# A change to a kernel

A Trainium2 kernel in raw Bass. Each change is traced through the code before it is run; then its result is given, and at the end why.

## The inputs

From the reference program:

~~~python
kernel_name = 'mk_seq_preln_d2_jaxref_r4_c357a1'
~~~

The reference program's inputs, by name, type and shape:

~~~text
L0_attn_x: float32 [4, 1024, 256]
L0_attn_Wp: float32 [256, 256]
L0_attn_bp: float32 [256]
L0_attn_Wq: float32 [256, 256]
L0_attn_bq: float32 [256]
L0_attn_Wk: float32 [256, 256]
L0_attn_bk: float32 [256]
L0_attn_Wv: float32 [256, 256]
L0_attn_bv: float32 [256]
L0_attn_Wo: float32 [256, 256]
L0_attn_bo: float32 [256]
L0_ffn_router_w: float32 [256, 8]
L0_ffn_router_b: float32 [8]
L0_ffn_expert_up: float32 [8, 1024, 256]
L0_ffn_expert_down: float32 [8, 256, 1024]
L1_attn_Wq: float32 [1024, 256]
L1_attn_Wk: float32 [1024, 256]
L1_attn_Wv: float32 [1024, 256]
L1_attn_Wa: float32 [1024, 256]
L1_attn_ba: float32 [1024]
L1_attn_Wb: float32 [16, 256]
L1_attn_bb: float32 [16]
L1_attn_Wg: float32 [16, 256]
L1_attn_bg: float32 [16]
L1_attn_WaR: float32 [1024, 256]
L1_attn_baR: float32 [1024]
L1_attn_Wo: float32 [256, 1024]
L1_attn_ln_w: float32 [256]
L1_attn_ln_b: float32 [256]
L1_ffn_w_gate: float32 [704, 256]
L1_ffn_w_up: float32 [704, 256]
L1_ffn_w_down: float32 [256, 704]
~~~

## The kernel

This version passes the check below. Parts that the changes do not touch are left out, as marked.

~~~python
from contextlib import ExitStack
import numpy as np
import concourse.bass as bass
from concourse import mybir
ALU = mybir.AluOpType
ACT = mybir.ActivationFunctionType
F32 = mybir.dt.float32
BF16 = mybir.dt.bfloat16
U32 = mybir.dt.uint32
AX = mybir.AxisListType.X
P = 128
D = 256
KD = D // P
LN_EPS = 1e-5
class Chain:
    def __init__(self, eng, sem, per_trip=0):
        self.eng, self.sem, self.base, self.per_trip, self.n, self.trip = eng, sem, 0, per_trip, 0, None
    def enter(self, trip, per_trip):
        self.base += self.n
        self.n, self.trip, self.per_trip = 0, trip, per_trip
    def leave(self, trips):
        assert self.n == self.per_trip, (self.n, self.per_trip)
        self.base += trips * self.per_trip
        self.n, self.trip = 0, None
    def link(self, ins, apart=False):
        self.n += 1
        ins.then_inc(self.sem, 1)
        at = self.base + self.n
        at = at if self.trip is None else self.trip * self.per_trip + at
        if apart and self.trip is not None:
            wait_apart(self.eng, self.sem, at)
        else:
            self.eng.wait_ge(self.sem, at)
# ... lines 34 to 36 left out
class Scope:
    def __init__(self, nc, stack, tag):
        self.nc, self.stack, self.tag = nc, stack, tag
    def sb(self, name, shape, dt=F32):
        return self.stack.enter_context(self.nc.sbuf_tensor(f"{self.tag}_{name}", shape, dt))
    def psum(self, name, cols=512):
        return self.stack.enter_context(self.nc.psum_tensor(f"{self.tag}_{name}", [P, cols], F32))
    def sem(self, name):
        return self.stack.enter_context(self.nc.semaphore(f"{self.tag}_{name}"))
def rows(ap2, n):
    return ap2.partition_broadcast(P)
def local_attention(nc, x_in, consts, w, x_out, B, S, H):
    DH = D // H
    NT = S // P
    SW = S + 2
    TRIPS = NT * B // 2
    UN = 4
    TRIPS2 = NT * B // UN
    scale = DH ** -0.5
    with ExitStack() as stack:
        m = Scope(nc, stack, "la")
        ident = m.sb("ident", [P, P])
        mhalf = m.sb("mhalf", [P, 1])
# ... lines 60 to 64 left out
        st = m.sb("st", [P, 2, 6]); mv = m.sb("mv", [P, 2, 2]); ve = m.sb("ve", [P, 2, 1]); rstd = m.sb("rstd", [P, 2, 1])
# ... lines 66 to 73 left out
        loaded = m.sem("loaded"); x_loaded = [m.sem(f"x_loaded{i}") for i in range(2)]
        var_ready = m.sem("var_ready"); rstd_ready = m.sem("rstd_ready"); z_ready = m.sem("z_ready")
        zT_psum = m.sem("zT_psum"); zT_ready = m.sem("zT_ready"); xp_psum = m.sem("xp_psum"); xp_ready = m.sem("xp_ready")
# ... lines 77 to 85 left out
        def _(sp):
# ... lines 87 to 109 left out
        def _(pool):
# ... lines 111 to 116 left out
        def _(dve):
# ... lines 118 to 155 left out
            def result(i, u):
                dve.wait_ge(proj_psum, i * UN + (u + 1))
                dve.wait_ge(stored[u], i * 16)
                nc.vector.tensor_tensor(y[:, u, :], ps_o[u % 2][:, 0:D], xb[:, u, :], ALU.add).then_inc(y_ready, 1)
# ... lines 160 to 165 left out
        def _(act):
            act.wait_ge(loaded, 16 * LOADS)
            with act.Fori(0, B) as b:
                with act.Fori(0, NT // 2) as i:
                    for u in range(2):
                        n = b * NT + i * 2 + u
                        act.wait_ge(zT_psum, n + 1)
                        nc.scalar.copy(zT[:, u], ps_t[u][:, 0:D].rearrange("p (k t) -> p k t", k=KD)).then_inc(zT_ready, 1)
# ... lines 174 to 177 left out
            act.wait_ge(xp_ready, KD * NT * B)
            by_batch = xpT[:].rearrange("p k (b s) -> p k b s", b=B)
            nc.scalar.copy(by_batch[:, :, :, 0:1], by_batch[:, :, :, S:S + 1]).then_inc(halo_ready, 1)
            nc.scalar.copy(by_batch[:, :, :, S + 1:S + 2], by_batch[:, :, :, 1:2]).then_inc(halo_ready, 1)
            act.wait_ge(halo_ready, 2)
            def copy_qkv(t, u):
                act.wait_ge(kv_used, t * UN)
                for j in range(4):
                    act.wait_ge(qkv_psum, t * (4 * UN) + (4 * u + j + 1))
                    dst, src = (qraw[:, u, :], ps_q[:, 0:D]) if j == 0 else (kv[:, u, j - 1, :], ps_kv[j - 1][:])
                    nc.scalar.copy(dst, src).then_inc(kv_copied, 1)
# ... lines 189 to 191 left out
            def copy_oT(t, u):
                act.wait_ge(oT_psum, t * UN + (u + 1))
                nc.scalar.copy(oT[:, u], ps_t[u % 2][:, 0:D].rearrange("p (k t) -> p k t", k=KD)).then_inc(oT_ready, 1)
            with act.Fori(0, B) as b:
                with act.Fori(0, NT // UN) as i:
                    t = b * (NT // UN) + i
                    act.wait_ge(qkv_psum, t * (4 * UN))
                    for u in range(UN):
                        nc.scalar.copy(win[:, u], xpT[:, :, bass.ds(b * SW + i * (UN * P) + u * P, P + 2)]).then_inc(win_ready, 1)
# ... lines 201 to 204 left out
        def _(pe):
            pe.wait_ge(loaded, 16 * LOADS)
            with pe.Fori(0, TRIPS) as t:
                for u in range(2):
                    n = t * 2 + u
                    pe.wait_ge(z_ready, n + 1)
                    for k in range(KD):
                        ins = nc.tensor.transpose(ps_t[u][:, k * P:(k + 1) * P], z[:, u, k * P:(k + 1) * P], ident[:])
                    ins.then_inc(zT_psum, 1)
                    pe.wait_ge(zT_ready, n + 1)
# ... lines 215 to 220 left out
            pe.wait_ge(xp_ready, KD * NT * B)
# ... lines 222 to 229 left out
            def output(t, u):
# ... lines 231 to 235 left out
                pe.wait_ge(y_ready, t * UN + max(u - 1, 0))
# ... lines 237 to 242 left out
def mixture_of_experts(nc, x_in, consts, w, x_out, T, E, F):
    TT = 512
    ST = TT // P
    TRIPS = T // TT
    FB = F // P
    UPS = 3
    with ExitStack() as stack:
        m = Scope(nc, stack, "moe")
        ident = m.sb("ident", [P, P]); mhalf = m.sb("mhalf", [P, 1]); iota = m.sb("iota", [P, E])
# ... lines 252 to 254 left out
        st = m.sb("st", [P, ST, 6]); mv = m.sb("mv", [P, ST, 2]); ve = m.sb("ve", [P, ST]); rstd = m.sb("rstd", [P, ST])
# ... lines 256 to 262 left out
        loaded = m.sem("loaded"); w_loaded = [m.sem(f"w_loaded{e}") for e in range(E)]
        x_loaded = [m.sem(f"x_loaded{b}") for b in range(2)]; var_ready = m.sem("var_ready"); rstd_ready = m.sem("rstd_ready"); z_ready = m.sem("z_ready")
        zT_psum = m.sem("zT_psum"); zT_ready = m.sem("zT_ready"); logit_psum = m.sem("logit_psum"); shifted = m.sem("shifted")
        exp_ready = m.sem("exp_ready"); chain = m.sem("chain"); up_psum = m.sem("up_psum"); h_ready = m.sem("h_ready")
        down_psum = m.sem("down_psum"); added = m.sem("added"); stored = [m.sem(f"stored{b}") for b in range(2)]
# ... lines 268 to 277 left out
        def _(sp):
            for dst, src in ((ident[:], consts["ident"]), (mhalf[:], consts["mhalf"]), (iota[:], consts["iota8"].partition_broadcast(P)),
                             (rw[:], w["router_w"].rearrange("(k p) n -> p k n", p=P)), (rb[:], w["router_b"].partition_broadcast(P))):
                sp.dma_start(dst, src).then_inc(loaded, 16)
            def load_x(i, b):
                sp.dma_start(acc[:, b], x_in[bass.ds(i * TT, TT), :].rearrange("(s p) d -> p s d", p=P)).then_inc(x_loaded[b], 16)
            load_x(0, 0)
            for e in range(E):
                sp.dma_start(up[:, e], w["upT"][e].rearrange("(k p) f -> p k f", p=P)).then_inc(w_loaded[e], 16)
                sp.dma_start(down[:, e], w["downT"][e].rearrange("(k p) f -> p k f", p=P)).then_inc(w_loaded[e], 16)
            def tile(i, b, trip, last):
                if not last:
                    sp.wait_ge(stored[1 - b], (trip + b) * 16)
                    load_x(i + 1, 1 - b)
                sp.wait_ge(added, (i + 1) * (E * ST))
                sp.dma_start(x_out[bass.ds(i * TT, TT), :].rearrange("(s p) d -> p s d", p=P), acc[:, b]).then_inc(stored[b], 16)
            every_tile(sp, tile)
            for b in range(2):
                sp.wait_ge(stored[b], 16 * (TRIPS // 2))
        @block.gpsimd
        def _(pool):
            pool.wait_ge(loaded, 16 * LOADS)
            with pool.Fori(0, TRIPS) as i:
                pool.wait_ge(var_ready, i + 1)
                nc.gpsimd.tensor_tensor(rstd[:], ve[:], mhalf[:].to_broadcast([P, ST]), ALU.pow).then_inc(rstd_ready, 1)
        @block.vector
        def _(dve):
            c = Chain(dve, chain)
            dve.wait_ge(loaded, 16 * LOADS)
            def norm(i, b, trip):
                dve.wait_ge(x_loaded[b], trip * 16 + 16)
                for s in range(ST):
                    ins = nc.vector.bn_stats(st[:, s, :], acc[:, b, s, :])
                c.link(ins, apart=True)
                for s in range(ST):
                    ins = nc.vector.bn_aggr(mv[:, s, :], st[:, s, :])
                c.link(ins)
                nc.vector.tensor_scalar(ve[:], mv[:, :, 1], LN_EPS, None, ALU.add).then_inc(var_ready, 1)
                dve.wait_ge(rstd_ready, i + 1)
                for s in range(ST):
                    nc.vector.tensor_scalar(z[:, s, :], acc[:, b, s, :], mv[:, s, 0:1], rstd[:, s:s + 1], ALU.subtract, ALU.mult).then_inc(z_ready, 1)
            def shift(i):
# ... lines 320 to 323 left out
                nc.vector.tensor_tensor(lm[:], lg[:], sm[:].unsqueeze(2).to_broadcast([P, ST, E]), ALU.subtract).then_inc(shifted, 1)
# ... lines 325 to 338 left out
            def tile(i, b, trip, last):
                for e in range(E):
# ... lines 341 to 347 left out
                    for s in range(ST):
# ... lines 349 to 351 left out
                        nc.vector.scalar_tensor_tensor(acc[:, b, s, :], ps_dn[s][:, 0:D], comb[:, b, s, e:e + 1], acc[:, b, s, :],
                                                       ALU.mult, ALU.add).then_inc(added, 1)
# ... lines 354 to 364 left out
        def _(act):
            def copy_zT(i, b):
                for k in range(KD):
                    act.wait_ge(zT_psum, i * KD + (k + 1))
                    nc.scalar.copy(zT[:, b, k, :], ps_t[:]).then_inc(zT_ready, 1)
# ... lines 370 to 372 left out
            def tile(i, b, trip, last):
                for e in range(E):
# ... lines 375 to 380 left out
                    for f in range(FB):
                        act.wait_ge(up_psum, i * (E * FB) + (e * FB + f + 1))
                        nc.scalar.activation(hT[e % 2][:, f, :], ps_up[(e * FB + f) % UPS][:], ACT.Gelu).then_inc(h_ready, 1)
# ... lines 384 to 387 left out
        def _(pe):
            pe.wait_ge(loaded, 16 * LOADS)
            def up_products(i, b, e):
                pe.wait_ge(w_loaded[e], 32)
                for f in range(FB):
                    n = e * FB + f
                    pe.wait_ge(h_ready, i * (E * FB) + max(n - UPS + 1, 0))
# ... lines 395 to 398 left out
            def down_products(i, e):
                pe.wait_ge(h_ready, i * (E * FB) + (e + 1) * FB)
# ... lines 401 to 406 left out
            def transposes(i):
                pe.wait_ge(shifted, i)
                for k in range(KD):
                    if k > 0:
                        pe.wait_ge(zT_ready, i * KD + k)
                    for s in range(ST):
                        pe.wait_ge(z_ready, i * ST + (s + 1))
                        ins = nc.tensor.transpose(ps_t[:, s * P:(s + 1) * P], z[:, s, k * P:(k + 1) * P], ident[:])
                    ins.then_inc(zT_psum, 1)
            def logits(i, b):
                pe.wait_ge(zT_ready, (i + 1) * KD)
# ... lines 418 to 435 left out
C = 32
HG = 4
def delta_consts():
# ... lines 439 to 445 left out
    nb = P // C
# ... lines 447 to 456 left out
def delta_attention(nc, x_in, consts, w, x_out, B, S, H, DH):
    DI = H * DH
# ... lines 459 to 462 left out
    with ExitStack() as stack:
        m = Scope(nc, stack, "da")
        ident = m.sb("ident", [P, P]); mhalf = m.sb("mhalf", [P, 1])
# ... lines 466 to 469 left out
        st = m.sb("st", [P, 2, 6]); mv = m.sb("mv", [P, 2, 2]); ve = m.sb("ve", [P, 2]); rstd = m.sb("rstd", [P, 2])
        e = m.sb("e", [P, 2, DI])
        sp = m.sb("sp", [P, 2, DI])
# ... lines 473 to 489 left out
        (loaded, x_loaded, var_ready, rstd_ready, z_ready, xn_ready, xT_psum, xT_ready, proj_psum, a_ready, k_ready, sq_ready, ss_ready, kinv_ready,
# ... lines 491 to 493 left out
         out_psum, out_ready, stored, xz_ready) = [m.sem(n) for n in names]
# ... lines 495 to 519 left out
        def _(sp_):
            rows_ = lambda a: a.partition_broadcast(P)
# ... lines 522 to 527 left out
            for dst, src in loads:
                sp_.dma_start(dst, src).then_inc(loaded, 16)
            def load_x(i):
                for b in range(B):
                    sp_.dma_start(x[b * C:(b + 1) * C, :], chunk_rows(x_in, i, b)).then_inc(x_loaded, 16)
            def chunk(i, last):
# ... lines 534 to 537 left out
                for b in range(B):
                    sp_.dma_start(chunk_rows(x_out, i, b), y[b * C:(b + 1) * C, :]).then_inc(stored, 16)
            load_x(0)
            every_chunk(sp_, chunk)
            sp_.wait_ge(stored, 16 * B * NCH)
        @block.gpsimd
        def _(pool):
            pool.wait_ge(loaded, 16 * LOADS)
            def norms(i):
                for n in range(2):
                    pool.wait_ge(var_ready, i * 2 + (n + 1))
                    nc.gpsimd.tensor_tensor(rstd[:, n:n + 1], ve[:, n:n + 1], mhalf[:], ALU.pow).then_inc(rstd_ready, 1)
            def chunk(i, last):
                pool.wait_ge(z_ready, i + 1)
                pool.wait_ge(out_ready, i)
                nc.gpsimd.tensor_tensor(xz[:], x[:], z[:], ALU.add).then_inc(xz_ready, 1)
                pool.wait_ge(ss_ready, i + 1)
                nc.gpsimd.tensor_tensor(kinv[:], ssm[:], mhalf[:].to_broadcast([P, H]), ALU.pow).then_inc(kinv_ready, 1)
# ... lines 556 to 558 left out
                nc.gpsimd.tensor_tensor(per_head(bv), per_head(v[:]), over_head(sig[:, 0:H]), ALU.mult).then_inc(bv_ready, 1)
                pool.wait_ge(q_ready, i + 1)
                for rec in range(2):
                    pool.wait_ge(g_ready, i * 4 + 2 * rec + 1)
                    pool.wait_ge(qp_ready, i * 2 + rec)
                    nc.gpsimd.tensor_tensor(Qp[rec][:], q[:], eG[:, rec], ALU.mult).then_inc(qp_ready, 1)
                nc.gpsimd.tensor_tensor(decay[:], fac[:, :, :, 0, :], prev_end[:], ALU.mult).then_inc(decay_ready, 1)
                pool.wait_ge(decay_ready, i + 1)
                pool.wait_ge(r_updated, i * NG)
                for rec in range(2):
                    st_ = M[:, rec].rearrange("p a b c -> p (a b) c")
                    nc.gpsimd.tensor_tensor(st_, st_, decay[:, rec].rearrange("p a b -> p (a b)").unsqueeze(2).to_broadcast([P, NHP * B, DH]), ALU.mult).then_inc(state_scaled, 1)
# ... lines 571 to 578 left out
        def _(dve):
# ... lines 580 to 583 left out
            dve.wait_ge(loaded, 16 * LOADS)
            flat = lambda a: a.rearrange("p q j c -> p (q j c)")
            def gram_mask(i, g, rec):
# ... lines 587 to 594 left out
                nc.vector.tensor_tensor(db[:, rec, 0, :, :, 1, :], nn[:, rec], eye[:].unsqueeze(1).unsqueeze(1).to_broadcast([P, 2, HJ, C]), ALU.add).then_inc(gram_ready, 1)
            def powers(i, g, lvl, rec):
                dve.wait_ge(dbl_psum, dbl_at(i, g, lvl, rec))
                out = power_ps[rec]
                if lvl > 0:
                    last = lvl == LEVELS - 1
                    ins = nc.vector.tensor_tensor(nn[:, rec] if last else db[:, rec, lvl % 2, :, :, 1, :], db[:, rec, (lvl - 1) % 2, :, :, 1, :], out[:, :, :, 1, :], ALU.add)
                    if last:
                        c.link(ins)
                        nc.vector.transpose(TT[:, rec, g % 2], nn[:, rec]).then_inc(y_ready, 1)
                        return
                nc.vector.tensor_copy(db[:, rec, lvl % 2, :, :, 0, :], out[:, :, :, 0, :])
                nc.vector.transpose(dbT[:, rec], out[:, :, :, 0, :]).then_inc(y_ready, 1)
            def add_bv(i, g):
                dve.wait_ge(w_psum, once(i, g))
                nc.vector.tensor_tensor(W[:, 0], wu_ps[:, :, 0], by_head(bv[:, g * GW:(g + 1) * GW]), ALU.add).then_inc(w_ready, 1)
            def clipped(i, g):
# ... lines 612 to 616 left out
                nc.vector.tensor_tensor(W[:, 1], wu_ps[:, :, 1], r[:], ALU.add).then_inc(wr_ready, 1)
            def update(i, g, rec):
                dve.wait_ge((ds_psum, dr_psum)[rec], once(i, g))
                st_ = M[:, rec, 2 * g:2 * g + 2].rearrange("p a b c -> p (a b c)")
                nc.vector.tensor_tensor(st_, pair[0][:, rec * 512:(rec + 1) * 512], st_, ALU.add).then_inc((s_updated, r_updated)[rec], 1)
            def layer_norms(i, step):
                def variance(n, src):
                    c.link(nc.vector.bn_stats(st[:, n], src[:]), apart=True)
                    c.link(nc.vector.bn_aggr(mv[:, n], st[:, n]))
                    nc.vector.tensor_scalar(ve[:, n:n + 1], mv[:, n, 1:2], LN_EPS, None, ALU.add).then_inc(var_ready, 1)
                if step == 0:
                    dve.wait_ge(x_loaded, i * (16 * B) + 16 * B)
                    variance(0, x)
                elif step == 1:
                    dve.wait_ge(rstd_ready, i * 2 + 1)
                    dve.wait_ge(xz_ready, i)
                    nc.vector.tensor_scalar(z[:], x[:], mv[:, 0, 0:1], rstd[:, 0:1], ALU.subtract, ALU.mult).then_inc(z_ready, 1)
                    dve.wait_ge(z_ready, i + 1)
                    variance(1, z)
                else:
                    dve.wait_ge(rstd_ready, i * 2 + 2)
# ... lines 638 to 640 left out
                    nc.vector.tensor_tensor(xn[:], xn[:], lnb[:], ALU.add).then_inc(xn_ready, 1)
            def chunk(i, last):
                for rec in range(2):
                    dve.wait_ge(proj_psum, i * 9 + (rec + 1))
                    nc.vector.tensor_tensor(sp[:, rec], pair[rec][:], ba[:, rec], ALU.add).then_inc(a_ready, 1)
# ... lines 646 to 649 left out
                nc.vector.tensor_tensor(bg[:], pair[3][:, 256:256 + 2 * H], bbg[:], ALU.add).then_inc(bg_ready, 1)
# ... lines 651 to 654 left out
                nc.vector.tensor_scalar(nsig[:], sig[:], -1.0, None, ALU.mult).then_inc(sig_ready, 1)
# ... lines 656 to 663 left out
                for rec in range(2):
                    dve.wait_ge(g_ready, i * 4 + 2 * rec + 1)
                    c.link(nc.vector.tensor_tensor(tmp[:], eG[:, rec], k[:], ALU.mult))
                    nc.vector.tensor_tensor(per_head(Kb[:, rec]), per_head(tmp[:]), over_head(nsig[:, rec * H:(rec + 1) * H]), ALU.mult).then_inc(kb_ready, 1)
# ... lines 668 to 670 left out
                    nc.vector.tensor_tensor(Km[:, rec], eGn[:, rec], k[:], ALU.mult).then_inc(km_ready, 1)
# ... lines 672 to 693 left out
                dve.wait_ge(stored, i * (16 * B))
                nc.vector.tensor_tensor(y[:], pair[1][:, 0:D], xz[:], ALU.add).then_inc(out_ready, 1)
            for step in range(3):
                layer_norms(0, step)
            with dve.Fori(0, NCH - 1) as i:
                c.enter(i, 40)
                chunk(i, False)
                c.leave(NCH - 1)
            chunk(NCH - 1, True)
        @block.scalar
        def _(act):
            def copy_u(i, g, rec):
                act.wait_ge((u_psum, ur_psum)[rec], once(i, g))
                for b in range(B):
                    ins = nc.scalar.copy(U[b * C:(b + 1) * C, rec, :, :, b, :], wu_ps[b * C:(b + 1) * C, :, 2 + rec])
                ins.then_inc((u_ready, ur_ready)[rec], 1)
            def copy_xT(i):
                act.wait_ge(xT_psum, i + 1)
                nc.scalar.copy(xnT[:], pair[3][:, 0:D].rearrange("p (k t) -> p k t", k=KD)).then_inc(xT_ready, 1)
            def chunk(i, last):
                act.wait_ge(proj_psum, i * 9 + 3)
                nc.scalar.copy(k[:], pair[2][:]).then_inc(k_ready, 1)
# ... lines 716 to 718 left out
                for rec in range(2):
                    act.wait_ge(a_ready, i * 2 + (rec + 1))
                    nc.scalar.activation(e[:, rec], sp[:, rec], ACT.Exp, scale=-1.0).then_inc(e_ready, 1)
                for rec in range(2):
                    act.wait_ge(e_ready, i * 2 + (rec + 1))
                    nc.scalar.activation(sp[:, rec], e[:, rec], ACT.Ln, bias=1.0).then_inc(sp_ready, 1)
# ... lines 725 to 731 left out
                for n, dst in ((0, FS[:, :, 1, :]), (1, FS[:, :, 0, :]), (2, FK[:, 0]), (3, FS[:, :, 2, :]), (4, FR[:, :, 0, :]), (5, FK[:, 1]), (6, FR[:, :, 1, :])):
                    act.wait_ge(ft_psum, i * 7 + (n + 1))
                    nc.scalar.copy(dst, pair[n % 4][:].rearrange("p (h t) -> p h t", t=P)).then_inc(ft_act, 1)
                for s in range(NG):
# ... lines 736 to 738 left out
                    nc.scalar.copy(by_head(o[:, s * GW:(s + 1) * GW]), po_ps[:, :, 1]).then_inc(o_ready, 1)
                act.wait_ge(oT_psum, i + 1)
                nc.scalar.copy(oT, pair[0][:].rearrange("p (h t) -> p h t", t=P)).then_inc(oT_ready, 1)
                if not last:
                    copy_xT(i + 1)
            act.wait_ge(loaded, 16 * LOADS)
# ... lines 745 to 747 left out
        def _(pe):
            mm = nc.tensor.matmul
            apart = lambda sem, at: wait_apart(pe, sem, at)
# ... lines 751 to 760 left out
            def double(i, g, lvl, rec):
                if lvl == 0:
                    apart(gram_ready, gram_at(i, g, rec))
                    apart(y_ready, i * (10 * NG) + 10 * g)
                else:
                    apart(y_ready, y_at(i, g, lvl - 1, rec))
# ... lines 767 to 775 left out
            def state_w(i, g, rec):
                if rec == 0:
                    apart(ur_ready, i * NG + g)
                else:
                    apart(u_ready, once(i, g))
# ... lines 781 to 786 left out
            def state_parts(i, g, rec):
                apart(o_ready, i * NG + g)
# ... lines 789 to 795 left out
            def solve(i, g, rec):
                apart((w_ready, wr_ready)[rec], once(i, g))
                apart(y_ready, y_at(i, g, LEVELS - 1, rec))
# ... lines 799 to 802 left out
            def inner_parts(i, g, rec):
                apart((u_ready, ur_ready)[rec], once(i, g))
# ... lines 805 to 811 left out
            def state_update(i, g, rec):
                for q_ in range(2):
                    for j in range(HJ):
                        col = (g * HG + 2 * j + q_) * DH
                        ins = mm(pair[0][feat(q_), rec * 512 + j * B * DH:rec * 512 + (j + 1) * B * DH], Km[:, rec, col:col + DH],
# ... lines 817 to 823 left out
            def transpose_x(i):
                pe.wait_ge(xn_ready, i + 1)
                for kk in range(KD):
                    ins = nc.tensor.transpose(pair[3][:, kk * P:(kk + 1) * P], xn[:, kk * P:(kk + 1) * P], ident[:])
                ins.then_inc(xT_psum, 1)
            def chunk(i, last):
# ... lines 830 to 843 left out
                for rec in range(2):
                    pe.wait_ge(sp_ready, i * 2 + (rec + 1))
                    for half in range(2):
                        ins = mm(pair[2 + rec][:, half * 512:(half + 1) * 512], cum[:], sp[:, rec, half * 512:(half + 1) * 512], start=True, stop=True)
                    ins.then_inc(proj_psum, 1)
                pe.wait_ge(q_ready, i + 1)
                for rec in range(2):
                    for hp in range(NHP):
                        ins = mm(pair[0][:, rec * 512 + hp * 2 * B:rec * 512 + (hp + 1) * 2 * B], sp[:, rec, hp * P:(hp + 1) * P], ends[:], start=True, stop=True)
                ins.then_inc(proj_psum, 1)
                for n, (src, ready) in enumerate((
# ... lines 855 to 858 left out
                    for sem, at in ready:
                        pe.wait_ge(sem, at)
                    for hp in range(NHP):
                        ins = nc.tensor.transpose(pair[n % 4][:, hp * P:(hp + 1) * P], src[:, hp * P:(hp + 1) * P], ident[:])
                    ins.then_inc(ft_psum, 1)
                pe.wait_ge(ft_act, i * 7 + 7)
                for slot in range(NG + 1):
                    g, s = slot, slot - 1
                    if slot == 1:
                        apart(state_scaled, i * 2 + 2)
                    for what in ORDER:
                        if what[0] in "GD":
                            if g >= NG:
                                continue
                            if what[0] == "D":
                                double(i, g, what[1], what[2])
                                continue
                            apart(*((r_updated, i * NG + max(s, 0)) if what[1] == 0 else (mask_done, gram_at(i, g, 0))))
                            gram(i, g, what[1])
                        elif s >= 0:
                            rec = int(what[1])
                            if what[0] == "S" and rec == 0:
                                apart(mask_done, gram_at(i, min(g, NG - 1), 1))
                            {"W": state_w, "V": state_parts, "U": solve, "I": inner_parts, "S": state_update}[what[0]](i, s, rec)
                pe.wait_ge(r_updated, (i + 1) * NG)
                pe.wait_ge(o_ready, (i + 1) * NG)
                for hp in range(NHP):
                    ins = nc.tensor.transpose(pair[0][:, hp * P:(hp + 1) * P], o[:, hp * P:(hp + 1) * P], ident[:])
                ins.then_inc(oT_psum, 1)
                if not last:
                    transpose_x(i + 1)
                pe.wait_ge(oT_ready, i + 1)
                for hp in range(NHP):
                    ins = mm(pair[1][:, 0:D], oT[:, hp, :], wo[:, hp, :], start=(hp == 0), stop=(hp == NHP - 1))
                ins.then_inc(out_psum, 1)
            pe.wait_ge(loaded, 16 * LOADS)
            transpose_x(0)
# ... lines 896 to 927 stand in the diff
                n = min(P, I - r * P)
                items.append((w[name][r * P:r * P + n, :], n, D, [guT[j][:, k, r * P:r * P + n] for k in range(KD)]))
# ... lines 930 to 935 stand in the diff
            for dst, src in ((ident[:], consts["ident"]), (mhalf[:], consts["mhalf"])):
# ... lines 937 to 1066 stand in the diff
            for n, (_, rows_, cols, dst) in enumerate(items):
                pe.wait_ge(w_quantised, n + 1)
                pe.wait_ge(wT_ready, n)
                for k in range(len(dst)):
                    width = min(P, cols - k * P)
                    ins = nc.tensor.transpose(ps_h[k // 4][0:width, (k % 4) * P:(k % 4) * P + rows_],
# ... lines 1073 to 1111 stand in the diff
    T = B * S
    streams = [nc.dram_tensor(f"stream{i}", (T, D), F32).ap() for i in range(3)]
    consts = {n: a[n] for n in ("ident", "mhalf", "iota8", "cum", "ends", "mask", "eye")}
    local_attention(nc, a["x"], consts, {n: a["L0_" + n] for n in ("WpT", "WqT", "WkvT", "WoT", "bp", "bq", "bk", "bv", "bo")}, streams[0], B, S, 16)
    mixture_of_experts(nc, streams[0], consts, {n: a[n] for n in ("router_w", "router_b", "upT", "downT")}, streams[1], T, 8, 1024)
    delta_attention(nc, streams[1], consts, {n: a["L1_" + n] for n in ("WaT", "WaRT", "WkT", "WqT", "WvT", "WbgT", "WoT", "ba", "baR", "bbg", "ln_w", "ln_b")},
                    streams[2], B, S, 16, 64)
    fp4_feed_forward(nc, streams[2], consts, {n: a[n] for n in ("w_gate", "w_up", "w_down")}, out.rearrange("b s d -> (b s) d"), T, 704)
def kernel(**inputs):
    import concourse.bacc as _bacc
    from concourse.bass_utils import run_bass_kernel_spmd as _run
    g = {n: np.asarray(v) for n, v in inputs.items()}
    t = lambda n: g[n].T
    arrays = {
        "x": g["L0_attn_x"],
        "L0_WpT": t("L0_attn_Wp"), "L0_WqT": t("L0_attn_Wq"), "L0_WkvT": np.concatenate([t("L0_attn_Wk"), t("L0_attn_Wv")], axis=1), "L0_WoT": t("L0_attn_Wo"),
        "L0_bp": g["L0_attn_bp"].reshape(KD, P).T, "L0_bq": g["L0_attn_bq"], "L0_bk": g["L0_attn_bk"], "L0_bv": g["L0_attn_bv"], "L0_bo": g["L0_attn_bo"],
        "router_w": g["L0_ffn_router_w"], "router_b": g["L0_ffn_router_b"],
        "upT": g["L0_ffn_expert_up"].transpose(0, 2, 1), "downT": g["L0_ffn_expert_down"].transpose(0, 2, 1),
        "L1_WaT": t("L1_attn_Wa"), "L1_WaRT": t("L1_attn_WaR"), "L1_WkT": t("L1_attn_Wk"), "L1_WqT": t("L1_attn_Wq"), "L1_WvT": t("L1_attn_Wv"),
        "L1_WbgT": np.concatenate([t("L1_attn_Wb"), t("L1_attn_Wg")], axis=1), "L1_WoT": t("L1_attn_Wo"),
        "L1_ba": g["L1_attn_ba"], "L1_baR": g["L1_attn_baR"], "L1_bbg": np.concatenate([g["L1_attn_bb"], g["L1_attn_bg"]]),
        "L1_ln_w": g["L1_attn_ln_w"], "L1_ln_b": g["L1_attn_ln_b"],
        "w_gate": g["L1_ffn_w_gate"], "w_up": g["L1_ffn_w_up"], "w_down": g["L1_ffn_w_down"],
        "ident": np.eye(P, dtype=np.float32), "mhalf": np.full((P, 1), -0.5, np.float32), "iota8": np.arange(8, dtype=np.float32),
# ... lines 1137 to 1140 left out
    for name, array in arrays.items():
# ... lines 1142 to 1147 left out
~~~

## The check

Each version is built for the chip and then run in the instruction-level simulator with its race detector on. The run must end, and the outputs must be finite and agree with the reference within bounds. A version can fail by a data race, a semaphore race, a deadlock, NaN or inf, wrong values, a read of memory that it has not written, or a refusal by the build. The simulator fills memory that was never written with NaN and refuses most reads of bytes that still belong to an earlier tile.

## Change 1, to the kernel above

~~~diff
--- before.py
+++ after.py
@@ -896,32 +896,37 @@
             every_chunk(pe, chunk)
 FP4_BLOCK = 16
 FP4_MAX = 6.0
+EXPONENT = 0x7F800000
+TIES_DOWN = 1.0 - 2.0 ** -23
+HALF_STEP = 1.5 * 2.0 ** 22
 def fp4_feed_forward(nc, x_in, consts, w, x_out, T, I):
     IC = -(-I // P)
     HI = I // 2
     NT = T // P
     UN = 4
     TRIPS = NT // UN
+    WIDE = UN * D
+    XB = 3
     with ExitStack() as stack:
         m = Scope(nc, stack, "ff")
         ident = m.sb("ident", [P, P]); mhalf = m.sb("mhalf", [P, 1])
         guT = [m.sb(f"guT{j}", [P, KD, I]) for j in range(2)]
         downT = m.sb("downT", [P, IC, D])
-        x = m.sb("x", [P, UN, D]); y = m.sb("y", [P, UN, D]); z = m.sb("z", [P, UN, D]); zqT = m.sb("zqT", [P, UN, KD, P])
-        st = m.sb("st", [P, UN, 6]); mv = m.sb("mv", [P, UN, 2]); ve = m.sb("ve", [P, UN, 1]); rstd = m.sb("rstd", [P, UN, 1])
-        raw = m.sb("raw", [P, UN, I]); mag = m.sb("mag", [P, UN, I]); sgn = m.sb("sgn", [P, UN, I])
-        ratio = m.sb("ratio", [P, I]); level = m.sb("level", [P, I]); above = m.sb("above", [P, I]); qz = m.sb("qz", [P, UN, D]); qh = m.sb("qh", [P, UN, I])
-        amax = m.sb("amax", [P, I // FP4_BLOCK]); scl = m.sb("scl", [P, I // FP4_BLOCK]); inv = m.sb("inv", [P, I // FP4_BLOCK])
-        silu = m.sb("silu", [P, UN, I]); hqT = m.sb("hqT", [P, UN, IC, P])
+        x = m.sb("x", [P, XB, UN, D]); y = m.sb("y", [P, UN, D]); z = m.sb("z", [P, UN, D]); qz = m.sb("qz", [P, UN, D])
+        zqT = m.sb("zqT", [P, 2, UN, KD, P])
+        st = m.sb("st", [P, UN, 6]); mv = m.sb("mv", [P, UN, 2]); ve = m.sb("ve", [P, UN]); rstd = m.sb("rstd", [P, UN])
+        raw = m.sb("raw", [P, 2, I]); h = m.sb("h", [P, 2, I]); qh = m.sb("qh", [P, 2, I]); silu = m.sb("silu", [P, 2, I])
+        ratio = m.sb("ratio", [P, WIDE]); expo = m.sb("expo", [P, WIDE]); magic = m.sb("magic", [P, WIDE]); level = m.sb("level", [P, WIDE])
+        amax = m.sb("amax", [P, WIDE // FP4_BLOCK]); scl = m.sb("scl", [P, WIDE // FP4_BLOCK]); inv = m.sb("inv", [P, WIDE // FP4_BLOCK])
+        hqT = m.sb("hqT", [P, 2, IC, P])
         ps_z = m.psum("ps_z"); ps_h = [m.psum(f"ps_h{i}") for i in range(2)]
         ps_g = [m.psum(f"ps_g{i}") for i in range(2)]; ps_u = [m.psum(f"ps_u{i}") for i in range(2)]; ps_y = m.psum("ps_y")
-        loaded = m.sem("loaded"); w_loaded = [m.sem(f"w_loaded{i}") for i in range(2)]; w_signs = m.sem("w_signs"); w_quantised = m.sem("w_quantised")
+        loaded = m.sem("loaded"); w_loaded = [m.sem(f"w_loaded{i}") for i in range(2)]; w_read = m.sem("w_read"); w_quantised = m.sem("w_quantised")
         wT_psum = m.sem("wT_psum"); wT_ready = m.sem("wT_ready"); chain = m.sem("chain")
-        x_loaded = [m.sem(f"x_loaded{i}") for i in range(UN)]; var_ready = m.sem("var_ready"); rstd_ready = m.sem("rstd_ready")
-        z_ready = m.sem("z_ready"); z_signs = m.sem("z_signs"); qz_ready = m.sem("qz_ready"); zT_psum = m.sem("zT_psum")
-        zT_ready = m.sem("zT_ready"); gu_psum = m.sem("gu_psum"); silu_ready = m.sem("silu_ready"); h_ready = m.sem("h_ready")
-        h_signs = m.sem("h_signs"); qh_ready = m.sem("qh_ready"); hT_psum = m.sem("hT_psum"); hT_ready = m.sem("hT_ready")
-        y_psum = m.sem("y_psum"); y_ready = m.sem("y_ready"); stored = [m.sem(f"stored{i}") for i in range(UN)]
+        x_loaded = [m.sem(f"x_loaded{i}") for i in range(XB)]; var_ready = m.sem("var_ready"); rstd_ready = m.sem("rstd_ready")
+        qz_ready = m.sem("qz_ready"); zT_psum = m.sem("zT_psum"); zT_ready = m.sem("zT_ready")
+        gu_psum = m.sem("gu_psum"); silu_ready = m.sem("silu_ready"); h_ready = m.sem("h_ready"); qh_ready = m.sem("qh_ready")
+        hT_psum = m.sem("hT_psum"); hT_ready = m.sem("hT_ready"); y_psum = m.sem("y_psum"); y_ready = m.sem("y_ready"); stored = [m.sem(f"stored{i}") for i in range(UN)]
         items = []
         for j, name in enumerate(("w_gate", "w_up")):
             for r in range(IC):
@@ -930,6 +935,7 @@
         for r in range(KD):
             items.append((w["w_down"][r * P:(r + 1) * P, :], P, I,
                           [downT[0:min(P, I - k * P), k, r * P:(r + 1) * P] for k in range(IC)]))
+        trip_rows = lambda a, t: a[t * (UN * P):(t + 1) * (UN * P), :].rearrange("(u p) d -> p u d", p=P)
         block = stack.enter_context(nc.Block())
         @block.sync
         def _(sp):
@@ -937,130 +943,138 @@
                 sp.dma_start(dst, src).then_inc(loaded, 16)
             for n, (src, rows_, cols, _) in enumerate(items):
                 if n >= 2:
-                    sp.wait_ge(w_signs, n - 1)
+                    sp.wait_ge(w_read, n - 1)
                 sp.dma_start(raw[0:rows_, n % 2, 0:cols], src).then_inc(w_loaded[n % 2], 16)
-            def load_x(i, u):
-                sp.dma_start(x[:, u, :], x_in[bass.ds(i * (UN * P) + u * P, P), :]).then_inc(x_loaded[u], 16)
-            def store_y(i, u):
-                sp.wait_ge(y_ready, i * UN + (u + 1))
-                sp.dma_start(x_out[bass.ds(i * (UN * P) + u * P, P), :], y[:, u, :]).then_inc(stored[u], 16)
-            for u in range(UN):
-                load_x(0, u)
-            with sp.Fori(0, TRIPS - 1) as i:
+                if n == 3:
+                    for t in range(2):
+                        sp.dma_start(x[:, t], trip_rows(x_in, t)).then_inc(x_loaded[t], 16)
+            for t in range(TRIPS):
+                if t + 2 < TRIPS:
+                    if t > 0:
+                        sp.wait_ge(y_ready, t * UN)
+                    sp.dma_start(x[:, (t + 2) % XB], trip_rows(x_in, t + 2)).then_inc(x_loaded[(t + 2) % XB], 16)
                 for u in range(UN):
-                    store_y(i, u)
-                    load_x(i + 1, u)
-            for u in range(UN):
-                store_y(TRIPS - 1, u)
+                    sp.wait_ge(y_ready, t * UN + u + 1)
+                    sp.dma_start(x_out[(t * UN + u) * P:(t * UN + u + 1) * P, :], y[:, u, :]).then_inc(stored[u], 16)
             for u in range(UN):
                 sp.wait_ge(stored[u], 16 * TRIPS)
         @block.gpsimd
         def _(pool):
             pool.wait_ge(loaded, 32)
-            with pool.Fori(0, TRIPS) as i:
-                for u in range(UN):
-                    pool.wait_ge(var_ready, i * UN + (u + 1))
-                    nc.gpsimd.tensor_tensor(rstd[:, u, :], ve[:, u, :], mhalf[:], ALU.pow).then_inc(rstd_ready, 1)
+            for t in range(TRIPS):
+                pool.wait_ge(var_ready, t + 1)
+                nc.gpsimd.tensor_tensor(rstd[:], ve[:], mhalf[:].to_broadcast([P, UN]), ALU.pow).then_inc(rstd_ready, 1)
         @block.vector
         def _(dve):
             c = Chain(dve, chain)
-            def fp4(n, cols, magnitude, sign, out, done):
+            def fp4(n, cols, src, out, done, after_read=None):
                 nb = cols // FP4_BLOCK
                 blocks = lambda a: a.rearrange("p (b e) -> p b e", e=FP4_BLOCK)
                 per_block = lambda a: a[0:n, 0:nb].unsqueeze(2).to_broadcast([n, nb, FP4_BLOCK])
-                r, l, a = ratio[0:n, 0:cols], level[0:n, 0:cols], above[0:n, 0:cols]
-                c.link(nc.vector.tensor_reduce(amax[0:n, 0:nb], blocks(magnitude), AX, ALU.max))
+                r, e, mg, l = ratio[0:n, 0:cols], expo[0:n, 0:cols], magic[0:n, 0:cols], level[0:n, 0:cols]
+                c.link(nc.vector.tensor_reduce(amax[0:n, 0:nb], blocks(src), AX, ALU.max, apply_absolute_value=True))
                 c.link(nc.vector.tensor_scalar(scl[0:n, 0:nb], amax[0:n, 0:nb], 1.0 / FP4_MAX, 1e-12, ALU.mult, ALU.max))
                 c.link(nc.vector.reciprocal(inv[0:n, 0:nb], scl[0:n, 0:nb]))
-                c.link(nc.vector.tensor_tensor(blocks(r), blocks(magnitude), per_block(inv), ALU.mult))
-                nc.vector.tensor_scalar(a, r, 0.25, None, ALU.is_gt)
-                c.link(nc.vector.tensor_scalar(l, r, 5.0, 2.0, ALU.is_gt, ALU.mult))
-                for at in (3.5, 2.5):
-                    c.link(nc.vector.scalar_tensor_tensor(l, r, at, l, ALU.is_gt, ALU.add))
-                c.link(nc.vector.scalar_tensor_tensor(l, l, 2.0, a, ALU.mult, ALU.add))
-                for at in (1.75, 1.25, 0.75):
-                    c.link(nc.vector.scalar_tensor_tensor(l, r, at, l, ALU.is_gt, ALU.add))
-                c.link(nc.vector.scalar_tensor_tensor(blocks(l), blocks(l), 0.5, per_block(scl), ALU.mult, ALU.mult))
-                nc.vector.tensor_tensor(out, l, sign, ALU.mult).then_inc(done, 1)
-            QL = 12
-            for n, (_, rows_, cols, _) in enumerate(items):
-                dve.wait_ge(w_signs, n + 1)
-                if n >= 2:
-                    dve.wait_ge(wT_psum, n - 1)
-                fp4(rows_, cols, mag[0:rows_, n % 2, 0:cols], sgn[0:rows_, n % 2, 0:cols], qh[0:rows_, n % 2, 0:cols], w_quantised)
-            def norm(i):
+                ins = nc.vector.scalar_tensor_tensor(blocks(r), blocks(src), TIES_DOWN, per_block(inv), ALU.mult, ALU.mult)
+                c.link(ins)
+                c.link(nc.vector.tensor_scalar(e.bitcast(U32), r.bitcast(U32), EXPONENT, None, ALU.bitwise_and))
+                c.link(nc.vector.tensor_scalar(mg, e, 1.0, HALF_STEP, ALU.max, ALU.mult))
+                c.link(nc.vector.tensor_tensor(l, r, mg, ALU.add))
+                c.link(nc.vector.tensor_tensor(l, l, mg, ALU.subtract))
+                nc.vector.tensor_tensor(blocks(out), blocks(l), per_block(scl), ALU.mult).then_inc(done, 1)
+            def norm(t):
+                b = t % XB
+                dve.wait_ge(x_loaded[b], 16 * (t // XB + 1))
                 for u in range(UN):
-                    dve.wait_ge(x_loaded[u], i * 16 + 16)
-                    ins = nc.vector.bn_stats(st[:, u, :], x[:, u, :])
-                c.link(ins, apart=True)
+                    ins = nc.vector.bn_stats(st[:, u, :], x[:, b, u, :])
+                c.link(ins)
                 for u in range(UN):
                     ins = nc.vector.bn_aggr(mv[:, u, :], st[:, u, :])
                 c.link(ins)
+                nc.vector.tensor_scalar(ve[:], mv[:, :, 1], LN_EPS, None, ALU.add).then_inc(var_ready, 1)
+            def round_z(t):
+                dve.wait_ge(rstd_ready, t + 1)
                 for u in range(UN):
-                    nc.vector.tensor_scalar(ve[:, u, :], mv[:, u, 1:2], LN_EPS, None, ALU.add).then_inc(var_ready, 1)
-                for u in range(UN):
-                    dve.wait_ge(rstd_ready, i * UN + (u + 1))
-                    nc.vector.tensor_scalar(z[:, u, :], x[:, u, :], mv[:, u, 0:1], rstd[:, u, :], ALU.subtract, ALU.mult).then_inc(z_ready, 1)
-            def round_z(i, u):
-                dve.wait_ge(z_signs, i * UN + (u + 1))
-                fp4(P, D, mag[:, u, 0:D], sgn[:, u, 0:D], qz[:, u, :], qz_ready)
-            def hidden(i, u):
-                dve.wait_ge(silu_ready, i * UN + (u + 1))
+                    ins = nc.vector.tensor_scalar(z[:, u, :], x[:, t % XB, u, :], mv[:, u, 0:1], rstd[:, u:u + 1], ALU.subtract, ALU.mult)
+                c.link(ins)
+                if t > 0:
+                    dve.wait_ge(zT_psum, t * 2)
+                fp4(P, WIDE, z[:].rearrange("p u d -> p (u d)"), qz[:].rearrange("p u d -> p (u d)"), qz_ready)
+            def hidden(n):
                 for j in range(2):
-                    nc.vector.tensor_tensor(raw[:, u, j * HI:(j + 1) * HI], silu[:, u, j * HI:(j + 1) * HI], ps_u[j][:, 0:HI], ALU.mult).then_inc(h_ready, 1)
-            def round_h(i, u):
-                dve.wait_ge(h_signs, i * UN + (u + 1))
-                fp4(P, I, mag[:, u, :], sgn[:, u, :], qh[:, u, :], qh_ready)
-            def result(i, u):
-                dve.wait_ge(y_psum, i * UN + (u + 1))
-                dve.wait_ge(stored[u], i * 16)
-                nc.vector.tensor_tensor(y[:, u, :], ps_y[:, 0:D], x[:, u, :], ALU.add).then_inc(y_ready, 1)
-            with dve.Fori(0, TRIPS) as i:
-                c.enter(i, 2 + 2 * UN * QL)
-                norm(i)
-                for step, u in ((round_z, 0), (round_z, 1), (hidden, 0), (round_z, 2), (round_h, 0), (hidden, 1), (round_z, 3), (round_h, 1),
-                                (result, 0), (hidden, 2), (round_h, 2), (result, 1), (hidden, 3), (round_h, 3), (result, 2), (result, 3)):
-                    step(i, u)
-                c.leave(TRIPS)
+                    dve.wait_ge(silu_ready, n * 2 + j + 1)
+                    ins = nc.vector.tensor_tensor(h[:, n % 2, j * HI:(j + 1) * HI], silu[:, n % 2, j * HI:(j + 1) * HI], ps_u[j][:, 0:HI], ALU.mult)
+                    ins.then_inc(h_ready, 1)
+                dve.wait_ge(h_ready, n * 2 + 2)
+            def round_h(n):
+                if n >= 2:
+                    dve.wait_ge(hT_psum, n - 1)
+                fp4(P, I, h[:, n % 2, :], qh[:, n % 2, :], qh_ready)
+            def result(n):
+                t, u = divmod(n, UN)
+                dve.wait_ge(y_psum, n + 1)
+                if t > 0:
+                    dve.wait_ge(stored[u], 16 * t)
+                nc.vector.tensor_tensor(y[:, u, :], ps_y[:, 0:D], x[:, t % XB, u, :], ALU.add).then_inc(y_ready, 1)
+            for n, (_, rows_, cols, _) in enumerate(items):
+                dve.wait_ge(w_loaded[n % 2], 16 * (n // 2 + 1))
+                if n >= 2:
+                    dve.wait_ge(wT_psum, n - 1)
+                fp4(rows_, cols, raw[0:rows_, n % 2, 0:cols], qh[0:rows_, n % 2, 0:cols], w_quantised)
+                dve.wait_ge(w_quantised, n + 1)
+                dve.sem_inc(w_read, 1)
+            norm(0)
+            round_z(0)
+            for n in range(NT):
+                t, u = divmod(n, UN)
+                if n == 0:
+                    dve.wait_ge(wT_psum, len(items))
+                hidden(n)
+                if u == 1 and t + 1 < TRIPS:
+                    norm(t + 1)
+                round_h(n)
+                if n >= 2:
+                    result(n - 2)
+                if u == 2 and t + 1 < TRIPS:
+                    round_z(t + 1)
+            result(NT - 2)
+            result(NT - 1)
         @block.scalar
         def _(act):
             for n, (_, rows_, cols, dst) in enumerate(items):
-                act.wait_ge(w_loaded[n % 2], 16 * (n // 2 + 1))
-                if n >= 2:
-                    act.wait_ge(w_quantised, n - 1)
-                nc.scalar.activation(mag[0:rows_, n % 2, 0:cols], raw[0:rows_, n % 2, 0:cols], ACT.Abs)
-                nc.scalar.activation(sgn[0:rows_, n % 2, 0:cols], raw[0:rows_, n % 2, 0:cols], ACT.Sign).then_inc(w_signs, 1)
                 act.wait_ge(wT_psum, n + 1)
                 for k, d in enumerate(dst):
                     ins = nc.scalar.copy(d, ps_h[k // 4][0:d.shape[0], (k % 4) * P:(k % 4) * P + rows_])
                 ins.then_inc(wT_ready, 1)
-            def signs_z(i, u):
-                act.wait_ge(z_ready, i * UN + (u + 1))
-                nc.scalar.activation(mag[:, u, 0:D], z[:, u, :], ACT.Abs)
-                nc.scalar.activation(sgn[:, u, 0:D], z[:, u, :], ACT.Sign).then_inc(z_signs, 1)
-            def copy_zT(i, u):
-                act.wait_ge(zT_psum, i * UN + (u + 1))
-                nc.scalar.copy(zqT[:, u], ps_z[:, 0:D].rearrange("p (k t) -> p k t", k=KD)).then_inc(zT_ready, 1)
-            def silus(i, u):
-                act.wait_ge(gu_psum, i * UN + (u + 1))
+            def copy_zT(t, p):
+                act.wait_ge(zT_psum, t * 2 + p + 1)
+                if t >= 2:
+                    act.wait_ge(gu_psum, 2 * (t - 1) * UN)
+                nc.scalar.copy(zqT[:, t % 2, 2 * p:2 * p + 2].rearrange("p u k t -> p (u k t)"), ps_z[:]).then_inc(zT_ready, 1)
+            def silus(n):
+                if n >= 2:
+                    act.wait_ge(h_ready, 2 * n - 2)
                 for j in range(2):
-                    ins = nc.scalar.activation(silu[:, u, j * HI:(j + 1) * HI], ps_g[j][:, 0:HI], ACT.Silu)
-                ins.then_inc(silu_ready, 1)
-            def signs_h(i, u):
-                act.wait_ge(h_ready, (i * UN + (u + 1)) * 2)
-                nc.scalar.activation(mag[:, u, :], raw[:, u, :], ACT.Abs)
-                nc.scalar.activation(sgn[:, u, :], raw[:, u, :], ACT.Sign).then_inc(h_signs, 1)
-            def copy_hT(i, u):
-                act.wait_ge(hT_psum, i * UN + (u + 1))
-                nc.scalar.copy(hqT[:, u, 0:4, :], ps_h[0][:].rearrange("p (k t) -> p k t", k=4))
-                nc.scalar.copy(hqT[:, u, 4, :], ps_h[1][:, 0:P])
-                nc.scalar.copy(hqT[0:I - 5 * P, u, 5, :], ps_h[1][0:I - 5 * P, P:2 * P]).then_inc(hT_ready, 1)
-            with act.Fori(0, TRIPS) as i:
-                for u in range(UN):
-                    signs_z(i, u)
-                for step, u in ((copy_zT, 0), (copy_zT, 1), (silus, 0), (signs_h, 0), (copy_zT, 2), (silus, 1), (signs_h, 1), (copy_hT, 0),
-                                (silus, 2), (copy_zT, 3), (signs_h, 2), (copy_hT, 1), (silus, 3), (signs_h, 3), (copy_hT, 2), (copy_hT, 3)):
-                    step(i, u)
+                    act.wait_ge(gu_psum, n * 2 + j + 1)
+                    nc.scalar.activation(silu[:, n % 2, j * HI:(j + 1) * HI], ps_g[j][:, 0:HI], ACT.Silu).then_inc(silu_ready, 1)
+            def copy_hT(n):
+                act.wait_ge(hT_psum, n + 1)
+                if n >= 2:
+                    act.wait_ge(y_psum, n - 1)
+                nc.scalar.copy(hqT[:, n % 2, 0:4, :], ps_h[0][:].rearrange("p (k t) -> p k t", k=4))
+                nc.scalar.copy(hqT[:, n % 2, 4, :], ps_h[1][:, 0:P])
+                nc.scalar.copy(hqT[0:I - 5 * P, n % 2, 5, :], ps_h[1][0:I - 5 * P, P:2 * P]).then_inc(hT_ready, 1)
+            for p in range(2):
+                copy_zT(0, p)
+            for n in range(NT):
+                t, u = divmod(n, UN)
+                silus(n)
+                if n >= 1:
+                    copy_hT(n - 1)
+                if u == 3 and t + 1 < TRIPS:
+                    for p in range(2):
+                        copy_zT(t + 1, p)
+            copy_hT(NT - 1)
         @block.tensor
         def _(pe):
             pe.wait_ge(loaded, 32)
@@ -1073,39 +1087,54 @@
                                               qh[0:rows_, n % 2, k * P:k * P + width], ident[0:rows_, 0:rows_])
                 ins.then_inc(wT_psum, 1)
             pe.wait_ge(wT_ready, len(items))
-            def transpose_z(i, u):
-                pe.wait_ge(qz_ready, i * UN + (u + 1))
-                pe.wait_ge(zT_ready, i * UN + u)
-                for k in range(KD):
-                    ins = nc.tensor.transpose(ps_z[:, k * P:(k + 1) * P], qz[:, u, k * P:(k + 1) * P], ident[:])
-                ins.then_inc(zT_psum, 1)
-            def gate_up(i, u):
-                pe.wait_ge(zT_ready, i * UN + (u + 1))
-                pe.wait_ge(h_ready, (i * UN + u) * 2)
+            def transpose_z(t):
+                for p in range(2):
+                    pe.wait_ge(qz_ready, t + 1)
+                    pe.wait_ge(zT_ready, t * 2 + p)
+                    for u in (2 * p, 2 * p + 1):
+                        for k in range(KD):
+                            col = ((u - 2 * p) * KD + k) * P
+                            ins = nc.tensor.transpose(ps_z[:, col:col + P], qz[:, u, k * P:(k + 1) * P], ident[:])
+                    ins.then_inc(zT_psum, 1)
+            def gate_up(n):
+                t, u = divmod(n, UN)
+                pe.wait_ge(zT_ready, t * 2 + u // 2 + 1)
                 for j in range(2):
+                    if n >= 1:
+                        pe.wait_ge(h_ready, (n - 1) * 2 + j + 1)
                     for g, bank in ((0, ps_g[j]), (1, ps_u[j])):
                         for k in range(KD):
-                            ins = nc.tensor.matmul(bank[:, 0:HI], zqT[:, u, k, :], guT[g][:, k, j * HI:(j + 1) * HI],
+                            ins = nc.tensor.matmul(bank[:, 0:HI], zqT[:, t % 2, u, k, :], guT[g][:, k, j * HI:(j + 1) * HI],
                                                    start=(k == 0), stop=(k == KD - 1))
-                ins.then_inc(gu_psum, 1)
-            def transpose_h(i, u):
-                pe.wait_ge(qh_ready, i * UN + (u + 1))
+                    ins.then_inc(gu_psum, 1)
+            def transpose_h(n):
+                pe.wait_ge(qh_ready, n + 1)
+                if n >= 1:
+                    pe.wait_ge(hT_ready, n)
                 for k in range(IC):
                     width = min(P, I - k * P)
-                    ins = nc.tensor.transpose(ps_h[k // 4][0:width, (k % 4) * P:(k % 4 + 1) * P], qh[:, u, k * P:k * P + width], ident[:])
+                    ins = nc.tensor.transpose(ps_h[k // 4][0:width, (k % 4) * P:(k % 4 + 1) * P], qh[:, n % 2, k * P:k * P + width], ident[:])
                 ins.then_inc(hT_psum, 1)
-            def down(i, u):
-                pe.wait_ge(hT_ready, i * UN + (u + 1))
-                pe.wait_ge(y_ready, i * UN + u)
+            def down(n):
+                pe.wait_ge(hT_ready, n + 1)
+                if n >= 1:
+                    pe.wait_ge(y_ready, n)
                 for k in range(IC):
                     width = min(P, I - k * P)
-                    ins = nc.tensor.matmul(ps_y[:, 0:D], hqT[0:width, u, k, :], downT[0:width, k, :], start=(k == 0), stop=(k == IC - 1))
+                    ins = nc.tensor.matmul(ps_y[:, 0:D], hqT[0:width, n % 2, k, :], downT[0:width, k, :], start=(k == 0), stop=(k == IC - 1))
                 ins.then_inc(y_psum, 1)
-            with pe.Fori(0, TRIPS) as i:
-                for step, u in ((transpose_z, 0), (gate_up, 0), (transpose_z, 1), (gate_up, 1), (transpose_z, 2), (transpose_h, 0), (down, 0),
-                                (gate_up, 2), (transpose_z, 3), (transpose_h, 1), (down, 1), (gate_up, 3),
-                                (transpose_h, 2), (down, 2), (transpose_h, 3), (down, 3)):
-                    step(i, u)
+            transpose_z(0)
+            for n in range(NT):
+                t, u = divmod(n, UN)
+                gate_up(n)
+                if n >= 1:
+                    transpose_h(n - 1)
+                if u == 3 and t + 1 < TRIPS:
+                    transpose_z(t + 1)
+                if n >= 1:
+                    down(n - 1)
+            transpose_h(NT - 1)
+            down(NT - 1)
 _OUT = (4, 1024, 256)
 def build(nc, a, out):
     B, S, _ = _OUT
~~~

### Trace

1. Hunks in order.
- Constants `EXPONENT`, `TIES_DOWN`, `HALF_STEP`; `WIDE` = 1024, `XB` = 3. With T = 4096: NT = 32, TRIPS = 8, I = 704, HI = 352, IC = 6.
- Buffers: `x` has three trip slots; `zqT`, `raw`, `h`, `qh`, `silu`, `hqT` have two; `mag`, `sgn`, `above` go; `expo`, `magic` come. The eight PSUM banks stay.
- Semaphores: `w_read` replaces `w_signs`; `z_ready` and the sign semaphores go; `x_loaded` has three.
- sync: unrolled; whole-trip loads of `x`.
- gpsimd: one pow per trip.
- vector: new `fp4`, `norm`, `round_z`, `hidden`, `round_h`, `result`, unrolled.
- scalar: no Abs/Sign; `copy_zT` per pair of tiles.
- tensor: `transpose_z` in pairs; `gu_psum` counts halves; a lag of one tile.

2. Space. Bytes per partition: guT 11264, downT 6144, x 12288, y/z/qz 12288, zqT 8192, raw/h/qh/silu 22528, the four WIDE buffers 16384, hqT 6144, plus small ones: about 96 KB, far under the roughly 208 KiB that the Trainium skill (SBUF) calls usable. PSUM: ps_z, two ps_h, two ps_g, two ps_u, ps_y: eight banks.

3. Is the new rounding the same function? r = src·(1−2^-23)·inv. Masking gives E = 2^floor(log2|r|), sign removed. `magic` = max(E,1)·1.5·2^22, whose ulp is 0.5·max(E,1): step 0.5 below 2, 1 in [2,4), 2 in [4,8). Those are the FP4 levels 0, .5, 1, 1.5, 2, 3, 4, 6. The old thresholds 0.25, 0.75, 1.25, 1.75, 2.5, 3.5, 5 used `is_gt`, so ties went down; the shrink by `TIES_DOWN` sends 5.0 to just under 5, hence 4. Negative r is symmetric. The block maximum is about 6 and rounds to 6. A zero block has scl 1e-12, r = 0, E = 0, clamped to 1, result 0. The add and the subtract are separate instructions with fp32 stores, so the rounding occurs. A last-bit difference of r can flip only elements at a threshold, as with the old `inv` product.

4. Does the mask instruction do a raw AND? Both operands are `bitcast(U32)`; in raw-bit mode an immediate is a raw 32-bit pattern (the Trainium skill, DVE scalar operands). 0x7F800000 as an integer is that pattern. How the builder encodes an integer immediate is not printed; that stays a residual risk, as do `apply_absolute_value` and `sem_inc`.

5. Dependencies inside `fp4`. Eight links: amax, scl, inv, r, e, mg, l, l. The last product reads `l` and `scl` and is not linked. Can the next `fp4` overwrite `scl` too early? Its first instruction is the reduce, linked: `self.eng.wait_ge(self.sem, at)` passes only after the reduce, and VectorE is strict FIFO, so the earlier product is finished. `Chain` has trip None, so counts run from 1 to 14·8 + 8·11 + 32·8 = 456 with no reset.

6. Weights: 14 items. sync waits `w_read` n−1 before refilling `raw[n%2]`. n = 2 waits 1, incremented after `dve.wait_ge(w_quantised, 1)`; the reads of `raw` are linked before that. One load per `w_loaded` semaphore is in flight, so 16·(n//2+1) is unambiguous. `qh[n%2]` is rewritten after `wT_psum` n−1, which covers item n−2. Item 5 has 64 rows, and every slice uses `rows_`. ACT waits `wT_psum` n+1, PE waits `wT_ready` n: no cycle.

7. `x`. Slots 0 and 1 load at n == 3, slot 2 at t = 0. At t = 1 trip 3 goes to slot 0 after `y_ready` ≥ 4, so results 0–3 have read it. t = 5 loads trip 7 into slot 1 after 20, so trip 4 is consumed. `norm(3)` waits 16·2 on slot 0. Each slot has at most one load outstanding.

8. `norm`/`round_z`. Order on VectorE: round_z(t), then norm(t+1). mv, ve and rstd are free because round_z(t) waited `rstd_ready` t+1 and linked its four subtractions. gpsimd overwrites `rstd` only after `var_ready` t+2. `qz` is rewritten after `zT_psum` 2t, both pairs of trip t−1. `z` is read only by linked instructions.

9. `zqT`. Column ((u−2p)·2+k)·128 fills ps_z 0..511, and `rearrange("p u k t -> p (u k t)")` has the same order. PE refills ps_z after `zT_ready` 2t+p. Slot reuse: t = 2 waits `gu_psum` 8 = tiles 0–3; t = 7 waits 48 = tiles 0–23, covering trip 5. gate_up waits 2t + u//2 + 1.

10. gate/up banks. gate_up(n) half j waits `h_ready` (n−1)·2+j+1. That product read ps_u[j] and silu half j, and the silu had read ps_g[j]; both banks are free. hidden waits `silu_ready` 2n+j+1, itself after `gu_psum` 2n+j+1, raised by the last ps_u[j] matmul. The removed combined increment is thus replaced per half. `silu[n%2]`: h_ready 2n−2 covers tile n−2. `h` is read only after `h_ready` 2n+2.

11. `qh`, `hqT`, ps_h, ps_y. Tile 0 writes `qh` after `wT_psum` 14. Tile n waits `hT_psum` n−1. ps_h is refilled after `hT_ready` n, and first after `wT_ready` 14. hqT waits `y_psum` n−1, i.e. down(n−2). hqT chunk 5 is written and read on 64 partitions only. ps_y waits `y_ready` n. `y[:, u]` waits `stored[u]` 16t, one store in flight each.

12. Does the lag deadlock? n = 2: gate_up(2) has h_ready 4; ACT silus(2), copy_hT(1); PE transpose_h(1), then down(1) wants y_ready 1. DVE does hidden(2), round_h(2) (hT_psum 1 is there), result(0) (y_psum 1 is there), round_z(1). So down(1) proceeds. n = 3: transpose_z(1) wants qz_ready 2, issued at n = 2; its second pair wants zT_ready 3, from ACT after silus(3) and copy_hT(2), whose hT_psum 3 precedes transpose_z(1). down(2) wants y_ready 2 from result(1), which needs down(1). A middle one, n = 15: the same pattern, with copy_zT(4) wanting gu_psum 24, long past. Tail: n = 31 does result(29) and down(30) with y_ready 30; result(30) gives 31; down(31) waits 31; result(31) ends it. norm(3) at n = 9 needs the sync iteration t = 1, after y_ready 4 from n = 5. No cycle remains.

13. Weighing. No unordered access, ambiguous wait or cycle was found. The riskiest new access is the ps_g/ps_u refill by halves, closed by `pe.wait_ge(h_ready, (n - 1) * 2 + j + 1)`; next is the third x slot, closed by `sp.wait_ge(y_ready, t * UN)`. The remaining doubt is in builder calls and the integer immediate. The version is expected to pass.

Verdict before the run: it passes the check (chance of passing: 87 in 100).

### Result

The version passed the check. It also gave the right result on a Trainium2 chip.

## Why change 1 passed

A near version failed with a semaphore race:

~~~text
SemaphoreRace: DVE (I-10879) waits for semaphore $246 ff_stored >= 16, which can be met by SP (I-10239) (incremented it to 16) and also by SP (I-10245) (incremented it to 64): on hardware the wait may pass after either.
~~~

From that version to this one:

~~~diff
--- before.py
+++ after.py
@@ -927,5 +927,5 @@
         qz_ready = m.sem("qz_ready"); zT_psum = m.sem("zT_psum"); zT_ready = m.sem("zT_ready")
         gu_psum = m.sem("gu_psum"); silu_ready = m.sem("silu_ready"); h_ready = m.sem("h_ready"); qh_ready = m.sem("qh_ready")
-        hT_psum = m.sem("hT_psum"); hT_ready = m.sem("hT_ready"); y_psum = m.sem("y_psum"); y_ready = m.sem("y_ready"); stored = m.sem("stored")
+        hT_psum = m.sem("hT_psum"); hT_ready = m.sem("hT_ready"); y_psum = m.sem("y_psum"); y_ready = m.sem("y_ready"); stored = [m.sem(f"stored{i}") for i in range(UN)]
         items = []
         for j, name in enumerate(("w_gate", "w_up")):
@@ -956,6 +956,7 @@
                 for u in range(UN):
                     sp.wait_ge(y_ready, t * UN + u + 1)
-                    sp.dma_start(x_out[(t * UN + u) * P:(t * UN + u + 1) * P, :], y[:, u, :]).then_inc(stored, 16)
-            sp.wait_ge(stored, 16 * NT)
+                    sp.dma_start(x_out[(t * UN + u) * P:(t * UN + u + 1) * P, :], y[:, u, :]).then_inc(stored[u], 16)
+            for u in range(UN):
+                sp.wait_ge(stored[u], 16 * TRIPS)
         @block.gpsimd
         def _(pool):
@@ -1014,5 +1015,5 @@
                 dve.wait_ge(y_psum, n + 1)
                 if t > 0:
-                    dve.wait_ge(stored, 16 * (n - UN + 1))
+                    dve.wait_ge(stored[u], 16 * t)
                 nc.vector.tensor_tensor(y[:, u, :], ps_y[:, 0:D], x[:, t % XB, u, :], ALU.add).then_inc(y_ready, 1)
             for n, (_, rows_, cols, _) in enumerate(items):
~~~

The easiest place to break is the reuse of `y[:, u]`: up to four output stores can be in flight while VectorE prepares to overwrite a slot. Here each slot has its own semaphore, and `dve.wait_ge(stored[u], 16 * t)` precedes the write. The store of trip t on that semaphore is issued only after `y_ready` t·4+u+1, which that same `result` raises. So at most one store per semaphore is outstanding, and the value 16·t has one meaning.

In the near version all stores raised one `stored`, and `result` waited `16 * (n - UN + 1)`. For n = 4 that is 16, the value in the message. The message says SP (I-10239) raised the semaphore to 16 and SP (I-10245) to 64, and either can meet the wait; 64 is four stores of 16, so likely the first and fourth stores of trip 0.

The deciding rule comes from the message and from the Trainium skill's DMA page: a DMA's increments come from engines that finish independently, and two DMAs in flight on one semaphore can fill each other's count, so a wait meant for one of them alone can pass early; one semaphore per in-flight slot prevents that. By that rule the near version could overwrite `y[:, 0]` while its store still reads it; not run on a chip. The final waits are 16·8 = 128 on each of four semaphores.

The trace in hindsight. The forecast was right. Step 11 decided the point the near run exposes: "`y[:, u]` waits `stored[u]` 16t, one store in flight each". Step 13 ranked the gate and up banks as riskiest instead, and step 10 closes those too.

Step 8 is false in "linked its four subtractions": `c.link(ins)` follows the loop, so only the fourth is linked, one link; the first three rest on VectorE's strict FIFO. Step 5's 11 per trip (8 + 2 + 1) already counts it so, and its total of 456 recounts correctly.

The pass settles step 4's doubts: the integer immediate, `apply_absolute_value` and `sem_inc` build and give right values, in the simulator and in the reported chip run.

To carry over. When several DMA stores may be in flight and a later write reuses one of their buffers, check that every increment the wait does not count is ordered after the wait or after the increments it counts; a semaphore raised by that slot's store alone, with at most one such store outstanding, is one way to ensure it.
